# A change to a kernel

A Trainium2 kernel in raw Bass. Each change is traced through the code before it is run; then its result is given, and at the end why.

## The inputs

From the reference program:

~~~python
kernel_name = 'mk_macaron_d1_jaxref_r2_a0cfcf'
_drawn_inputs = setup_inputs
def setup_inputs(seed: int=0):
    np.random.seed(seed)
    _w = jnp.asarray
    def _L0_attn_setup():
        import jax, jax.numpy as jnp
        import numpy as np
        import math
        B, T, E = (1, 1024, 512)
        H = 16
        D = E // H
        L = 64
        key = jax.random.key(seed)
        ks = jax.random.split(key, 7)
        s = lambda fan: 1.0 / math.sqrt(fan)
        return {'hidden_states': jax.random.normal(ks[0], (B, T, E), dtype=jnp.float32), 'Wq': jax.random.normal(ks[1], (E, E), dtype=jnp.float32) * s(E), 'Wk_down': jax.random.normal(ks[2], (L, E), dtype=jnp.float32) * s(E), 'Wv_down': jax.random.normal(ks[3], (L, E), dtype=jnp.float32) * s(E), 'q_to_latent': jax.random.normal(ks[4], (H, D, L), dtype=jnp.float32) * s(D), 'v_up': jax.random.normal(ks[5], (H, L, D), dtype=jnp.float32) * s(L), 'Wout': jax.random.normal(ks[6], (E, E), dtype=jnp.float32) * s(E)}
    _L0_attn_in = _L0_attn_setup()
    def _L0_ffn_setup():
        import jax, jax.numpy as jnp
        import numpy as np
        CAPACITY_RATIO = 0.75
        key = jax.random.key(seed)
        k1, k2, k3 = jax.random.split(key, 3)
        B, L, D = (4, 4096, 512)
        x = jax.random.normal(k1, (B, L, D), dtype=jnp.float32)
        w_router = jax.random.normal(k2, (D,), dtype=jnp.float32) * 0.02
        w_block = jax.random.normal(k3, (D, D), dtype=jnp.float32) * 0.02
        return {'x': x, 'w_router': w_router, 'w_block': w_block}
    _L0_ffn_in = _L0_ffn_setup()
    _d = {'L0_attn_hidden_states': _L0_attn_in['hidden_states'], 'L0_attn_Wq': _L0_attn_in['Wq'], 'L0_attn_Wk_down': _L0_attn_in['Wk_down'], 'L0_attn_Wv_down': _L0_attn_in['Wv_down'], 'L0_attn_q_to_latent': _L0_attn_in['q_to_latent'], 'L0_attn_v_up': _L0_attn_in['v_up'], 'L0_attn_Wout': _L0_attn_in['Wout'], 'L0_ffn_w_router': _L0_ffn_in['w_router'], 'L0_ffn_w_block': _L0_ffn_in['w_block']}
    _x0 = _d['L0_attn_hidden_states']
    _d['L0_attn_hidden_states'] = jax.random.normal(jax.random.fold_in(jax.random.key(seed), 1), (8, 1024, 512), dtype=_x0.dtype)
    del _x0
    return _d
def setup_inputs(seed=0):
    import zlib
    import numpy as np
    out = dict(_drawn_inputs(seed))
    spreads = {}
    factors = {}
    for name, (base, spread) in spreads.items():
        noise = np.random.default_rng([zlib.crc32(name.encode()), seed]).standard_normal(out[name].shape)
        drawn = base * np.exp(spread * noise) if base else spread * noise
        out[name] = jnp.asarray(drawn.astype(out[name].dtype))
    for name, factor in factors.items():
        out[name] = (out[name] * factor).astype(out[name].dtype)
    return out
~~~

## The kernel

This version passes the check below. Parts that the changes do not touch are left out, as marked.

~~~python
from contextlib import ExitStack
import concourse.bass as bass
from concourse import mybir
F32 = mybir.dt.float32
F32R = mybir.dt.float32r
BF16 = mybir.dt.bfloat16
ACT = mybir.ActivationFunctionType
ALU = mybir.AluOpType
AX_X = mybir.AxisListType.X
P = 128
BANK = 512
EPS = 1e-5
CAPACITY = 0.75
FAR = -1e30
B, T, E, L, DH = 8, 1024, 512, 64, 32
HD = E
NT, NK, NQ, HQ, NC = T // P, E // P, HD // P, P // DH, T // BANK
TC = NT // NC
KEEP = max(1, int(T * CAPACITY))
SCALE = float(L) ** -0.5
SLOTS = 4
class Once:
    def __init__(self, eng):
        self.eng, self.seen = eng, {}
    def wait_ge(self, sem, value):
        if value > self.seen.get(sem.num, 0):
            self.seen[sem.num] = value
            self.eng.wait_ge(sem, value)
def width(c, j):
    return BANK - max(0, P * j - BANK * c)
def diagonal(c, j):
# ... lines 32 to 40 stand in the diff
        out += chunk
        upto = len(extra) * min(max(n + 1 - first, 0), last - first) // (last - first)
        while at < upto:
            out += extra[at]
            at += 1
    while at < len(extra):
        out += extra[at]
        at += 1
# ... lines 49 to 55 stand in the diff
        for n in range(1, TC):
            ahead = [("NO", s, b, tiles[n + 1])] if n + 1 < TC else []
            out.append(ahead + [("T", s, b, tiles[n])])
        return out
# ... lines 60 to 63 left out
    def project(b):
# ... lines 65 to 81 left out
        for g in range(NQ):
            for c in range(NC):
                out += [("K", b, g, c), ("V", b, n)] + splits[n:n + 1]
                n += 1
# ... lines 86 to 121 stand in the diff
        out = [[("O", b, i)] for i in range(TC)]
        out += [norms(2, b, 0)] + [[("O", b, i)] for i in range(TC, NT)]
        out[-1] += ([("W2", b + 2, "q")] if b + 2 < B else [])
        out += [turns(2, b, 0)[0] + norms(2, b, 1)] + turns(2, b, 0)[1:] + [[("SC", 1, b, 0)]]
# ... lines 126 to 134 left out
    sched = [("XL", 0, 0), ("XL", 0, 1)] + norms(0, 0, 0) + norms(0, 0, 1) + sum(front(0), []) + project(0)
    sched += sum(maxima(0, 0), [])
    for b in range(B):
        groups = attention(b)
        for g in range(NQ):
            chunks = groups[g]
            if g == 0 and b > 0:
                tail = ending(b - 1)
                if b + 1 < B:
                    tail.append([("XL", b + 1, 0), ("XL", b + 1, 1)])
                else:
# ... lines 146 to 152 stand in the diff
        if b + 1 < B:
            sched += project(b + 1)
            sched += weave(back(b), maxima(b + 1, 0), 1, len(back(b)))
        else:
# ... lines 157 to 163 stand in the diff
def macaron(nc, x, w_q, w_lat, w_qk, w_vu, w_out, w_router, w_block, scratch_q, scratch_o, spill_x, out):
    sched, beside = program_order()
    assert len(set(sched)) == len(sched)
    nth, counts = {}, {}
    for e in sched:
        counts[e[0]] = nth[e] = counts.get(e[0], 0) + 1
    x1_nth, load_nth = {}, {}
    for e in sched:
        if e[0] in ("O", "CB"):
# ... lines 173 to 179 stand in the diff
    before = {}
    def take(kind, first, size, count):
        ring[kind] = ring.get(kind, 0) + count
        return [first + n % size for n in range(ring[kind] - count, ring[kind])]
    for e in sched:
        k = e[0]
# ... lines 186 to 197 stand in the diff
            own = banks[e] = [6 + (k == "DEN")]
        elif (k in ("T", "SC", "SCOL") and e[1] == 0) and e[2] > 0:
            own = banks[e] = take("F", 4, 2, 1)
        elif (k in ("T", "SC", "SCOL", "F") and e[1] == 0) or (k == "T" and e[1] == 1) or k in ("LAT", "Q", "K", "V"):
            own = banks[e] = take("G", 0, 6, 1)
        elif k in ("T", "SC", "SCOL", "F", "O"):
            own = banks[e] = take("B", 4, 4, 1)
# ... lines 205 to 208 left out
        before[e] = [users[n] for n in own if n in users]
# ... lines 210 to 213 left out
    with ExitStack() as ctx:
        top = [-(-nc.sbuf_base // 32) * 32]
        def over(name, offset, shape, dt=F32):
            return nc.alloc_sbuf_tensor_at(name=name, shape=shape, dtype=dt, offset=offset)
        def sb(name, shape, dt=F32):
            size = 2 if dt == BF16 else 4
            for n in shape[1:]:
                size *= n
            offset = top[0]
            top[0] += -(-size // 32) * 32
            assert top[0] <= nc.sbuf_usable_end, (name, top[0], nc.sbuf_usable_end)
            return over(name, offset, shape, dt)
        def sem(name):
            return ctx.enter_context(nc.semaphore(name))
        x1 = sb("x1", [P, NT, E])
# ... lines 229 to 233 left out
        region = [top[0] + 32768 * n for n in range(3)]
# ... lines 235 to 237 left out
        nt_l = [over(f"nt{n}_l", region[n] + 16384, [P, NK, T], F32R) for n in range(3)]
        nt_act = [over(f"nt{n}_act", region[n], [P, NK, T]) for n in range(3)]
        prs = [over(f"pr{n}", region[n], [P, SLOTS, HQ, BANK]) for n in range(3)]
        raw_b, raw_o, raw_q = (over(f"raw_{w}", region[0] + 8192 * n, [P, NK, E]) for n, w in enumerate("boq"))
# ... lines 242 to 248 stand in the diff
        act_b = over("act_b", ht_at, [P, NT, E])
        norm = sb("norm", [P, 2, E])
        row_at = top[0]
        srow, junk = sb("srow", [P, T]), sb("junk", [P, 2, T], BF16)
        lat_h, lat_l = over("lat_h", row_at, [P, T], F32R), over("lat_l", row_at + 4096, [P, T], F32R)
        acc_sb, rden = sb("acc_sb", [P, BANK]), sb("rden", [P, BANK])
# ... lines 255 to 261 stand in the diff
        var = sb("var", [P, NT])
        rstd, nmr = sb("rstd", [P, 3, NT]), sb("nmr", [P, 3, NT])
        scol, ahead, rest = sb("scol", [P, NT]), sb("ahead", [P, NT, 3]), sb("rest", [P, NT])
        sel, gain, shift = sb("sel", [P, 2, NT]), sb("gain", [P, 2, NT]), sb("shift", [P, 2, NT])
# ... lines 266 to 272 stand in the diff
        raw_in = [sem(f"raw_in{n}") for n in range(6)]
        split, scr_out = sem("split"), sem("scr_out")
        pool_init, consts, dve_step = sem("pool_init"), sem("consts"), sem("dve_step")
        minus_ready, gx_ready = sem("minus_ready"), sem("gx_ready")
        x_in, x_sp, x_out = ([sem(f"{n}{c}") for c in range(NC)] for n in ("x_in", "x_sp", "x_out"))
        w2_in = sem("w2_in")
        row = [sem(f"row{c}") for c in range(NC)]
        var_ready, rstd_ready, nmr_ready, no_ready = sem("var_ready"), sem("rstd_ready"), sem("nmr_ready"), sem("no_ready")
# ... lines 281 to 283 left out
        f_done, gelu_ready, x1_ready = sem("f_done"), sem("gelu_ready"), sem("x1_ready")
        lat_done, lath_ready, latl_ready = sem("lat_done"), sem("lath_ready"), sem("latl_ready")
        q_done, qh_ready, ql_ready = sem("q_done"), sem("qh_ready"), sem("ql_ready")
        k_done, kh_ready, kl_ready = sem("k_done"), sem("kh_ready"), sem("kl_ready")
        v_done, v_ready = sem("v_done"), sem("v_ready")
        mx_done, mx_free, max_ready = sem("mx_done"), sem("mx_free"), sem("max_ready")
        s_done, exp_ready, mask_ready = sem("s_done"), sem("exp_ready"), sem("mask_ready")
        pv_done, ac_ready, den_done, den_free = sem("pv_done"), sem("ac_ready"), sem("den_done"), sem("den_free")
        xt_done, xt_free = sem("xt_done"), sem("xt_free")
        heads_ready, hsh_ready, hsl_ready, o_done = sem("heads_ready"), sem("hsh_ready"), sem("hsl_ready"), sem("o_done")
        def freed(e, place):
# ... lines 295 to 307 left out
            sems = {"T": tl_ready, "SC": srow_ready, "SCOL": scol_ready, "LAT": latl_ready, "Q": ql_ready, "K": kl_ready,
# ... lines 309 to 312 left out
                return nt_act[(b + 2) % 3][:, :, P * i:P * (i + 1)]
            return act_b[:, i, :].rearrange("p (k t) -> p k t", k=NK)
        def nt_of(s, b):
            n = b % 3 if s == 2 else (b + 2) % 3
# ... lines 317 to 324 stand in the diff
        block = ctx.enter_context(nc.Block())
        @block.sync
        def _(eng):
            sp = Once(eng)
# ... lines 329 to 331 left out
            for e in sched:
                k = e[0]
                if k == "XL":
                    b, c = e[1:]
                    if b == 1:
                        sp.wait_ge(x_sp[c], 16)
                        sp.wait_ge(no_ready, nth["NO", 1, 0, TC * c + TC - 1])
                    elif b > 1:
                        sp.wait_ge(x_out[c], 16 * (b - 1))
                    eng.dma_start(x1[:, TC * c:TC * (c + 1), :],
                                  x[b, rows(c), :].rearrange("(i p) e -> p i e", p=P)).then_inc(x_in[c], 16)
                    if (b, c) == (0, 1):
                        for n, (dst, src) in enumerate(raws):
# ... lines 345 to 348 left out
                            elif src is None:
                                eng.dma_start(dst[0:L, :], w_qk).then_inc(raw_in[n], 16)
                                eng.dma_start(dst[L:P, :], w_vu).then_inc(raw_in[n], 16)
# ... lines 352 to 365 left out
                elif k == "XR":
                    b, c = e[1:]
                    if b + 1 < B:
                        sp.wait_ge(x_sp[c], 16 * (b + 2))
                        sp.wait_ge(no_ready, nth["NO", 1, b + 1, TC * c + TC - 1])
                    else:
                        sp.wait_ge(x_out[c], 16 * b)
                    eng.dma_start(x1[:, TC * c:TC * (c + 1), :], spill_x[b % 2, rows(c), :].rearrange("(i p) e -> p i e", p=P)
                                  ).then_inc(x_in[c], 16)
                elif k == "OUT":
                    b, c = e[1:]
                    sp.wait_ge(x1_ready, x1_nth["CB", 1, b, TC * c + TC - 1])
                    eng.dma_start(out[b, rows(c), :].rearrange("(i p) e -> p i e", p=P), x1[:, TC * c:TC * (c + 1), :]
                                  ).then_inc(x_out[c], 16)
                elif k == "W2":
                    b, which = e[1:]
                    if which == "o":
                        sp.wait_ge(q_done, last_q * (b + 2))
                    else:
                        sp.wait_ge(o_done, last_o * (b - 1))
                    src = scratch_o if which == "o" else scratch_q
                    eng.dma_start(w2_h[:].bitcast(F32), src[0]).then_inc(w2_in, 16)
                    eng.dma_start(w2_l[:].bitcast(F32), src[1]).then_inc(w2_in, 16)
                elif k == "XT":
                    b, g, c = e[1:]
# ... lines 391 to 397 stand in the diff
        @block.gpsimd
        def _(eng):
            pool = Once(eng)
            nc.gpsimd.memset(minus_f[:], -1.0).then_inc(consts, 1)
            nc.gpsimd.memset(half[:], -0.5).then_inc(consts, 1)
# ... lines 403 to 417 stand in the diff
                k = e[0]
# ... lines 419 to 426 stand in the diff
                    pool.wait_ge(route_ready, nth["RF", f, b])
                    pool.wait_ge(no_ready, nth["NO", 2 * f, b, i])
                    nc.gpsimd.tensor_scalar(x1[:, i, :], x1[:, i, :], gain[:, f, i:i + 1], shift[:, f, i:i + 1],
                                            ALU.mult, ALU.add).then_inc(gx_ready, 1)
                elif k == "HS":
                    b, g, c = e[1:]
                    high, low = nt_of(2, b)
                    cols = slice(c * BANK, (c + 1) * BANK)
                    pool.wait_ge(hsh_ready, nth[e])
                    nc.gpsimd.tensor_tensor(low[:, g, cols], ht[:, g, cols], high[:, g, cols].bitcast(F32), ALU.subtract
# ... lines 437 to 445 stand in the diff
        def _(eng):
            act = Once(eng)
            def copy(dst, src):
                return nc.scalar.activation(dst, src, ACT.Copy)
            highs = [(wr_h, raw_r), (wb_h, raw_b), (wlat_h, raw_lat), (wkv_h, raw_kv), (w2_h, raw_o), (w2_h, raw_q)]
            for n, (dst, raw) in enumerate(highs):
                act.wait_ge(raw_in[n], 16 * (NK if n == 0 else 2 if n == 3 else 1))
                if n == 5:
# ... lines 454 to 460 stand in the diff
                if k == "NO":
                    s, b, i = e[1:]
                    act.wait_ge(nmr_ready, nth["NM", s, b, i // TC])
                    if nth[e] > 2:
                        act.wait_ge(t_done, nth[e] - 2)
                    nc.scalar.activation(norm[:, nth[e] % 2, :], x1[:, i, :], ACT.Identity, bias=nmr[:, s, i:i + 1],
                                         scale=rstd[:, s, i:i + 1]).then_inc(no_ready, 1)
                elif k == "T":
                    s, b, i = e[1:]
                    act.wait_ge(t_done, nth[e])
                    if s == 2:
                        act.wait_ge(o_done, nth["O", b, i])
                    copy(nt_of(s, b)[0][:, :, P * i:P * (i + 1)], bank(e).rearrange("p (k t) -> p k t", k=NK)
                         ).then_inc(th_ready, 1)
                elif k == "SC":
                    f, b, c = e[1:]
                    latents = b + 1 if f and b + 1 < B else b if f else b - 1
                    if latents >= 0:
                        act.wait_ge(v_done, nth["V", latents, NT - 1])
                        act.wait_ge(k_done, nth["K", latents, NQ - 1, NC - 1])
# ... lines 481 to 483 left out
                    copy(srow[:, c * BANK:(c + 1) * BANK], bank(e)).then_inc(srow_ready, 1)
                elif k == "G":
                    f, b, i = e[1:]
                    if f == 1:
                        act.wait_ge(hsl_ready, nth["HS", b, NQ - 1, NC - 1])
# ... lines 489 to 491 left out
                elif k == "LAT":
                    b, c = e[1:]
                    act.wait_ge(lat_done, nth[e])
                    act.wait_ge(route_ready, nth["RF", 0, b])
                    copy(lat_h[:, c * BANK:(c + 1) * BANK], bank(e)).then_inc(lath_ready, 1)
                elif k == "Q":
# ... lines 498 to 504 stand in the diff
                    act.wait_ge(k_done, nth[e])
                    copy(qk_of(b, g)[2][:, c * BANK:(c + 1) * BANK], bank(e)).then_inc(kh_ready, 1)
                elif k == "V":
                    act.wait_ge(v_done, nth[e])
                    copy(v_sb[:, e[2], :], bank(e)).then_inc(v_ready, 1)
                elif k == "HS":
                    b, g, c = e[1:]
                    act.wait_ge(heads_ready, nth["HE", b, NQ - 1, 0])
# ... lines 513 to 537 stand in the diff
                for k in range(n):
                    for t, (lhs, rhs) in enumerate(terms):
# ... lines 540 to 545 stand in the diff
                    pe.wait_ge(*freed(*user))
                if k == "T":
                    s, b, i = e[1:]
# ... lines 549 to 553 left out
                elif k == "SC":
                    f, b, c = e[1:]
                    pe.wait_ge(split, 2)
                    pe.wait_ge(tl_ready, nth["T", 2 * f, b, TC * (c + 1) - 1])
                    passes(bank(e), (wr_h, wr_l), nt_of(2 * f, b), NK, lambda w, n: w[:, n:n + 1].broadcast_to([P, P]),
                           lambda t, n: t[:, n, c * BANK:(c + 1) * BANK]).then_inc(sc_done, 1)
# ... lines 560 to 566 left out
                elif k == "F":
                    f, b, i = e[1:]
                    pe.wait_ge(split, 4)
                    pe.wait_ge(tl_ready, nth["T", 2 * f, b, i])
                    passes(bank(e), nt_of(2 * f, b), (wb_h, wb_l), NK, lambda t, n: t[:, n, P * i:P * (i + 1)],
                           lambda w, n: w[:, n, :]).then_inc(f_done, 1)
                elif k == "LAT":
                    b, c = e[1:]
                    pe.wait_ge(split, 6)
                    pe.wait_ge(tl_ready, nth["T", 1, b, TC * (c + 1) - 1])
                    passes(bank(e), (wlat_h, wlat_l), nt_of(1, b), NK, lambda w, n: w[:, n, :],
                           lambda t, n: t[:, n, c * BANK:(c + 1) * BANK]).then_inc(lat_done, 1)
                elif k == "Q":
# ... lines 580 to 583 left out
                    pe.wait_ge(tl_ready, nth["T", 1, b, TC * (c + 1) - 1])
                    passes(bank(e), (w2_h, w2_l), nt_of(1, b), NK, lambda w, n: w[:, n, P * g:P * (g + 1)],
                           lambda t, n: t[:, n, c * BANK:(c + 1) * BANK]).then_inc(q_done, 1)
                elif k == "K":
# ... lines 588 to 590 left out
                    passes(bank(e), (wkv_h, wkv_l), (lat_h, lat_l), 1, lambda w, n: w[0:L, P * g:P * (g + 1)],
                           lambda t, n: t[0:L, c * BANK:(c + 1) * BANK]).then_inc(k_done, 1)
                elif k == "V":
                    b, i = e[1:]
                    pe.wait_ge(latl_ready, nth["LAT", b, i // TC])
# ... lines 596 to 641 stand in the diff
                    eng.transpose(bank(e)[0:HQ * TC, 0:P], mx[:, c, :, :].rearrange("p h i -> p (h i)"), ident[:]
# ... lines 643 to 663 stand in the diff
                    pe.wait_ge(w2_in, 32 * w2_nth.get(("W2", b, "o"), len(w2_loads)))
                    pe.wait_ge(hsl_ready, nth["HS", b, NQ - 1, i // TC])
                    passes(bank(e), nt_of(2, b), (w2_h, w2_l), NK, lambda t, n: t[:, n, P * i:P * (i + 1)],
                           lambda w, n: w[:, n, :]).then_inc(o_done, 1)
        @block.vector
        def _(eng):
            dve = Once(eng)
            count, junked = [0], [0, 0]
            def step(ins):
                count[0] += 1
                ins.then_inc(dve_step, 1)
                return count[0]
# ... lines 676 to 679 left out
            def split_low(n):
                dst, raw, high = lows[n]
                dve.wait_ge(split, 2 * n + 1)
# ... lines 683 to 702 stand in the diff
                elif k == "NM":
                    s, b, c = e[1:]
                    own = slice(TC * c, TC * (c + 1))
                    dve.wait_ge(rstd_ready, nth["RS", s, b, c])
# ... lines 707 to 715 left out
                elif k == "SCOL":
                    dve.wait_ge(scol_done, nth[e])
                    nc.vector.tensor_copy(scol[:], bank(e)[:, 0:NT]).then_inc(scol_ready, 1)
                elif k == "RT":
                    f, b, i = e[1:]
                    dve.wait_ge(scol_ready, nth["SCOL", f, b])
                    dve.wait_ge(srow_ready, nth["SC", f, b, NC - 1])
                    settled()
                    here, own = P * i, scol[:, i:i + 1]
# ... lines 725 to 731 left out
                elif k == "RF":
# ... lines 733 to 742 left out
                    nc.vector.tensor_scalar(gain[:, f, :], gain[:, f, :], 1.0, None, ALU.add).then_inc(route_ready, 1)
                elif k == "CB":
# ... lines 745 to 747 left out
                    own = x1[:, i, :].rearrange("p (k t) -> p k t", k=NK)
                    nc.vector.scalar_tensor_tensor(out=own, in0=act_of(f, b, i), scalar=sel[:, f, i:i + 1], in1=own,
                                                   op0=ALU.mult, op1=ALU.add).then_inc(x1_ready, 1)
                elif k == "LAT":
# ... lines 752 to 754 left out
                    nc.vector.tensor_tensor(lat_l[:, cols], bank(e), lat_h[:, cols].bitcast(F32), ALU.subtract).then_inc(latl_ready, 1)
                elif k == "Q":
# ... lines 757 to 759 left out
                    nc.vector.tensor_tensor(low, bank(e), high.bitcast(F32), ALU.subtract).then_inc(ql_ready, 1)
                elif k == "K":
                    b, g, c = e[1:]
                    high, low = (m[:, c * BANK:(c + 1) * BANK] for m in qk_of(b, g)[2:4])
# ... lines 764 to 779 stand in the diff
                        nc.vector.tensor_copy(mx[:, 0, :, :], part[:, :, :, 0]).then_inc(max_ready, 1)
                elif k == "XT":
                    b, g, c = e[1:]
                    dve.wait_ge(xt_done, nth[e])
                    dve.wait_ge(row[1 - c], 16 * (NQ * b + g + 1 - c))
                    nc.vector.tensor_copy(mxt[:], bank(e)[0:HQ * TC, 0:P]).then_inc(xt_free, 1)
# ... lines 786 to 792 stand in the diff
                    dve.wait_ge(den_free, nth[e])
                    step(nc.vector.reciprocal(rc[:, :, 0], rden[:].rearrange("p (n r) -> p n r", r=DH)[:, :, 0]))
                    settled()
                    step(nc.vector.transpose(rden[:].rearrange("p (n r) -> p n r", r=DH), rc[:].broadcast_to([P, BANK // DH, DH])))
                    dve.wait_ge(ac_ready, nth["AC", b, g, c])
                    settled()
                    nc.vector.tensor_tensor(heads, acc_sb[:], rden[:], ALU.mult).then_inc(heads_ready, 1)
                elif k == "O":
                    b, i = e[1:]
                    dve.wait_ge(x_in[i // TC], 16 * load_nth["XR", b, i // TC])
                    dve.wait_ge(o_done, nth[e])
                    nc.vector.tensor_tensor(x1[:, i, :], bank(e), x1[:, i, :], ALU.add).then_inc(x1_ready, 1)
# ... lines 805 to 830 left out
~~~

## The check

Each version is built for the chip and then run in the instruction-level simulator with its race detector on. The run must end, and the outputs must be finite and agree with the reference within bounds. A version can fail by a data race, a semaphore race, a deadlock, NaN or inf, wrong values, a read of memory that it has not written, or a refusal by the build. The simulator fills memory that was never written with NaN and refuses most reads of bytes that still belong to an earlier tile.

## Change 1, to the kernel above

~~~diff
--- before.py
+++ after.py
@@ -32,9 +32,27 @@
     return j >= TC * c
 def key_width(i, n):
     return min(BANK, P * (i + 1) - BANK * n)
-def blocks_of(c):
-    tiles = list(reversed(range(TC * c, TC * (c + 1))))
-    return [(i, n) for n in range(c + 1) for i in tiles]
+SCORES = [[(1, 0)], [(1, 1)], [(1, 2)], [(1, 3)], [(1, 4)], [(1, 5), (1, 7)], [(1, 6), (0, 2)], [(0, 0)], [(0, 1), (0, 3)]]
+MAXIMA = [[(7, 0)], [(6, 0)], [(5, 0)], [(4, 0)], [(7, 1)], [(6, 1), (4, 1)], [(5, 1), (1, 0)], [(3, 0)], [(2, 0), (0, 0)]]
+ADDED = [[(1, 0)], [(1, 1)], [(1, 2)], [(1, 3)], [(1, 4)], [(1, 5), (1, 7)], [(1, 6)], [(0, 0), (0, 2)], [(0, 1), (0, 3)]]
+UNITS = len(SCORES)
+LAST = {1: 6, 0: 8}
+LAST_TILE = {1: 6, 0: 3}
+UNIT_OF = {seg: u for u, segs in enumerate(SCORES) for seg in segs}
+def score_parts(u):
+    at, out = 0, []
+    for c, j in SCORES[u]:
+        out.append((c, j, at, width(c, j)))
+        at += width(c, j)
+    assert at == BANK
+    return out
+def max_parts(u):
+    at, out = 0, []
+    for i, n in MAXIMA[u]:
+        out.append((i, n, at, key_width(i, n)))
+        at += key_width(i, n)
+    assert at == BANK
+    return out
 def weave(main, extra, first, last):
     out, at = [], 0
     for n, chunk in enumerate(main):
@@ -49,7 +67,7 @@
     return out
 def program_order():
     def norms(s, b, c):
-        return [("ST", s, b, c), ("RS", s, b, c), ("NM", s, b, c)]
+        return [("ST", s, b, i) for i in range(TC * c, TC * (c + 1))] + [("VA", s, b, c), ("RS", s, b, c), ("NM", s, b, c)]
     def turns(s, b, c):
         tiles = list(range(TC * c, TC * (c + 1)))
         out = [[("NO", s, b, tiles[0]), ("NO", s, b, tiles[1]), ("T", s, b, tiles[0])]]
@@ -86,36 +104,41 @@
         return out
     def maxima(b, g):
         out = []
-        for c in (1, 0):
-            out += [[("MX", b, g, i, n, 0), ("MX", b, g, i, n, 1)] for i, n in blocks_of(c)]
-            out += [[("MC", b, g, c), ("XT", b, g, c)]]
+        for u in range(UNITS):
+            out.append([("MX", b, g, u, 0), ("MX", b, g, u, 1)])
+            out += [[("MC", b, g, c), ("XT", b, g, c)] for c in range(NC) if LAST[c] == u]
         return out
     def attention(b):
-        steps = [(g, c, j) for g in range(NQ) for c in (1, 0) for j in range(TC * (c + 1))]
+        units = [(g, u) for g in range(NQ) for u in range(UNITS)]
         groups = [[] for _ in range(NQ)]
         def combined(n, p):
-            g, c, j = steps[n]
-            out = [("S", b, g, c, j, p)]
-            return out + ([("MX", b, g + 1, *blocks_of(c)[j], 1 - p)] if g + 1 < NQ else [])
+            g, u = units[n]
+            if g + 1 < NQ:
+                return [("S", b, g, u, p), ("MX", b, g + 1, u, 1 - p)]
+            return [("S", b, g, u, 0), ("S", b, g, u, 1)] if p == 0 else []
+        def closes(n):
+            g, u = units[n]
+            return [(b, g + 1, c) for c in range(NC) if LAST[c] == u] if g + 1 < NQ else []
+        def gathered(n):
+            return [("MC", *e) for e in closes(n)]
         def turned(n):
-            g, c, j = steps[n]
-            return [("XT", b, g + 1, c)] if g + 1 < NQ and j == TC * (c + 1) - 1 else []
-        def gathered(n):
-            g, c, j = steps[n]
-            return [("MC", b, g + 1, c)] if turned(n) else []
+            return [("XT", *e) for e in closes(n)]
         def mask(n):
-            return [("AM", b, *steps[n])] if diagonal(*steps[n][1:]) else []
+            g, u = units[n]
+            return [("AM", b, g, c, j) for c, j in SCORES[u] if diagonal(c, j)]
+        def added(n, add, then):
+            g, u = units[n]
+            out = [(add, b, g, c, j) for c, j in ADDED[u]]
+            return out + [(then, b, g, c) for c in range(NC) if LAST[c] == u]
         def values(n):
-            g, c, j = steps[n]
-            return [("PV", b, g, c, j)] + ([("AC", b, g, c)] if j == TC * (c + 1) - 1 else [])
+            return added(n, "PV", "AC")
         def sums(n):
-            g, c, j = steps[n]
-            return [("DEN", b, g, c, j)] + ([("HE", b, g, c)] if j == TC * (c + 1) - 1 else [])
-        for n in range(len(steps)):
-            g = steps[n][0]
+            return added(n, "DEN", "HE")
+        for n in range(len(units)):
+            g = units[n][0]
             groups[g].append(combined(n, 0) + (values(n - 2) if n >= 2 else []))
             groups[g].append(combined(n, 1) + mask(n) + gathered(n) + (turned(n - 1) if n else []) + (sums(n - 2) if n >= 2 else []))
-        last = len(steps) - 1
+        last = len(units) - 1
         groups[-1].append(values(last - 1) + sums(last - 1) + values(last) + sums(last))
         return groups
     def back(b):
@@ -146,7 +169,7 @@
                     tail.append([("XR", b, 0), ("XR", b, 1)])
                 chunks = [weave(chunks, tail, 0, len(chunks) // 2)]
             if g == 2 and b + 1 < B:
-                chunks = chunks[:2] + [norms(0, b + 1, 0)] + chunks[2:4] + [norms(0, b + 1, 1)] + chunks[4:]
+                chunks = [weave(chunks, [[e] for c in range(NC) for e in norms(0, b + 1, c)], 0, len(chunks))]
             if g == NQ - 1 and b + 1 < B:
                 chunks = [weave(chunks, front(b + 1), 0, len(chunks) - 2)]
             sched += sum(chunks, [])
@@ -157,7 +180,7 @@
             sched += [("HS", b, g, c) for c in range(NC) for g in range(NQ)] + sum(back(b), []) + sum(ending(b), [])
     beside, taken = {}, set()
     for e, after in zip(sched, sched[1:]):
-        if e not in taken and after[0] == "MX" and (e[0] == "S" or e[:5] == after[:5]):
+        if e not in taken and e[0] in ("S", "MX") and after[0] in ("S", "MX") and (e[0] != after[0] or e[:4] == after[:4]):
             beside[e] = after
             taken.add(after)
     return sched, beside
@@ -173,7 +196,7 @@
             x1_nth[e] = len(x1_nth) + 1
         if e[0] in ("XL", "XR"):
             load_nth[e] = 1 + sum(1 for o in load_nth if o[2] == e[2])
-    steps = [e[1:5] for e in sched if e[0] == "S" and e[5] == 0]
+    steps = [e[1:4] for e in sched if e[0] == "S" and e[4] == 0]
     step_nth = {e: n for n, e in enumerate(steps)}
     beside_of = {m: e for e, m in beside.items()}
     banks, users, ring = {}, {}, {}
@@ -186,12 +209,8 @@
         if e in beside_of:
             continue
         if k in ("S", "MX"):
-            alone = k == "MX" or e not in beside
-            own = take("N", 0, 4, 4 if e in beside else 2) if alone else take("A", 0, 6, 4)
-            if e in beside:
-                banks[e], banks[beside[e]] = own[1::2], own[0::2]
-            else:
-                banks[e] = own
+            own = take("N", 0, 4, 4) if k == beside[e][0] else take("A", 0, 6, 4)
+            banks[e], banks[beside[e]] = own[1::2], own[0::2]
         elif k == "XT":
             own = banks[e] = take("N", 0, 4, 1) if e[2] == 0 else take("A", 0, 6, 1)
         elif k in ("PV", "DEN"):
@@ -242,7 +261,7 @@
         raw_lat = over("raw_lat", region[0] + 24576, [P, NK, P])
         raw_kv = over("raw_kv", region[0] + 26624, [P, HD])
         raw_r = over("raw_r", region[0] + 28672, [P, NK])
-        minus_f = over("minus_f", region[0] + 28704, [P, P])
+        minus_f = over("minus_f", region[0] + 28704, [P, 1])
         v_sb = sb("v_sb", [P, NT, HD])
         ht_at = top[0]
         ht = sb("ht", [P, NQ, T])
@@ -255,7 +274,7 @@
         rc = sb("rc", [P, BANK // DH, 1])
         earlier = sb("earlier", [P, P], BF16)
         ident = sb("ident", [P, P])
-        ident_b, mask_b = sb("ident_b", [P, P], BF16), sb("mask_b", [P, P], BF16)
+        mask_b = sb("mask_b", [P, BANK], BF16)
         ones = sb("ones", [P, DH])
         half = sb("half", [P, NT])
         stats, mv = sb("stats", [P, NT, 6]), sb("mv", [P, NT, 2])
@@ -266,7 +285,7 @@
         part = sb("part", [P, HQ, TC, NC])
         mx = sb("mx", [P, NC, HQ, TC])
         mxt = sb("mxt", [HQ * TC, P], F32R)
-        mrow, minus = sb("mrow", [P, T], F32R), sb("minus", [P, P], F32R)
+        mrow, minus = sb("mrow", [P, T], F32R), sb("minus", [P, 1], F32R)
         psum = ctx.enter_context(nc.psum_tensor("psum", [P, 8 * BANK], F32))
         def bank(e, place=0):
             return psum[:, BANK * banks[e][place]:BANK * (banks[e][place] + 1)]
@@ -317,8 +336,11 @@
             return nt_h[n], nt_l[n]
         def qk_of(b, g):
             return parts[(b + g // 2) % 3][4 * (g % 2):4 * (g % 2) + 4]
-        def pr_of(b, g, c, j):
-            return prs[(b + 2) % 3][:, step_nth[b, g, c, j] % SLOTS, :, :]
+        def pr_of(b, g, u):
+            return prs[(b + 2) % 3][:, step_nth[b, g, u] % SLOTS, :, :]
+        def exps_of(b, g, c, j):
+            at, w = next((at, w) for *seg, at, w in score_parts(UNIT_OF[c, j]) if seg == [c, j])
+            return pr_of(b, g, UNIT_OF[c, j])[:, :, at:at + w], w
         w2_loads = [e for e in sched if e[0] == "W2"]
         w2_nth = {e: n + 1 for n, e in enumerate(w2_loads)}
         last_q, last_o = NQ * NC, NT
@@ -391,7 +413,7 @@
                     sp.wait_ge(xt_free, nth[e])
                     if g or b:
                         was = (b, g - 1) if g else (b - 1, NQ - 1)
-                        sp.wait_ge(s_done, nth["S", *was, c, TC * (c + 1) - 1, 1])
+                        sp.wait_ge(s_done, nth["S", *was, LAST[c], 1])
                     eng.dma_start(mrow[0:P:DH, BANK * c:BANK * (c + 1)].bitcast(F32), mxt[:].bitcast(F32)).then_inc(row[c], 16)
             for c in range(NC):
                 sp.wait_ge(x_out[c], 16 * B)
@@ -403,15 +425,13 @@
             nc.gpsimd.memset(ones[:], 1.0).then_inc(consts, 1)
             nc.gpsimd.memset(ahead[:], 0.0).then_inc(consts, 1)
             nc.gpsimd.memset(ident[:], 0.0).then_inc(pool_init, 1)
-            nc.gpsimd.memset(ident_b[:], 0.0).then_inc(pool_init, 1)
             nc.gpsimd.memset(mask_b[:], 0.0).then_inc(pool_init, 1)
             nc.gpsimd.memset(earlier[:], 1.0).then_inc(pool_init, 1)
-            pool.wait_ge(pool_init, 4)
-            for m in (ident, ident_b):
-                nc.gpsimd.affine_select(out=m[:], in_=m[:], compare_op=ALU.not_equal, fill=1.0, base=0,
-                                        pattern=[[-1, P]], channel_multiplier=1).then_inc(consts, 1)
-            nc.gpsimd.affine_select(out=mask_b[:], in_=mask_b[:], compare_op=ALU.is_ge, fill=FAR, base=0,
+            pool.wait_ge(pool_init, 3)
+            nc.gpsimd.affine_select(out=ident[:], in_=ident[:], compare_op=ALU.not_equal, fill=1.0, base=0,
                                     pattern=[[-1, P]], channel_multiplier=1).then_inc(consts, 1)
+            nc.gpsimd.affine_select(out=mask_b[:], in_=mask_b[:], compare_op=ALU.is_ge, fill=FAR, base=BANK - P,
+                                    pattern=[[-1, BANK]], channel_multiplier=1).then_inc(consts, 1)
             nc.gpsimd.affine_select(out=earlier[:], in_=earlier[:], compare_op=ALU.is_gt, fill=0.0, base=0,
                                     pattern=[[-1, P]], channel_multiplier=1).then_inc(consts, 1)
             for e in sched:
@@ -419,8 +439,8 @@
                 if k == "RS":
                     s, b, c = e[1:]
                     own = slice(TC * c, TC * (c + 1))
-                    pool.wait_ge(consts, 8)
-                    pool.wait_ge(var_ready, nth["ST", s, b, c])
+                    pool.wait_ge(consts, 7)
+                    pool.wait_ge(var_ready, nth["VA", s, b, c])
                     nc.gpsimd.tensor_tensor(rstd[:, s, own], var[:, own], half[:, own], ALU.pow).then_inc(rstd_ready, 1)
                 elif k == "GX":
                     f, b, i = e[1:]
@@ -437,9 +457,8 @@
                                             ).then_inc(hsl_ready, 1)
                 elif k == "AM":
                     b, g, c, j = e[1:]
-                    w = width(c, j)
-                    pool.wait_ge(exp_ready, 2 * nth["S", b, g, c, j, 1])
-                    tri = pr_of(b, g, c, j)[:, :, BANK - w:BANK - w + P]
+                    pool.wait_ge(exp_ready, 2 * nth["S", b, g, UNIT_OF[c, j], 1])
+                    tri = exps_of(b, g, c, j)[0][:, :, 0:P]
                     nc.gpsimd.affine_select(out=tri, in_=tri, compare_op=ALU.is_ge, fill=0.0, base=0,
                                             pattern=[[0, HQ], [1, P]], channel_multiplier=-1).then_inc(mask_ready, 1)
         @block.scalar
@@ -454,7 +473,7 @@
                     act.wait_ge(scr_out, 32)
                 copy(dst[:], raw[:]).then_inc(split, 1)
                 act.wait_ge(split, 2 * n + 2)
-            act.wait_ge(consts, 8)
+            act.wait_ge(consts, 7)
             copy(minus[:], minus_f[:]).then_inc(minus_ready, 1)
             for e in sched:
                 k = e[0]
@@ -498,7 +517,7 @@
                     b, g, c = e[1:]
                     act.wait_ge(q_done, nth[e])
                     if b:
-                        act.wait_ge(den_done, nth["DEN", b - 1, NQ - 1, 0, TC - 1])
+                        act.wait_ge(den_done, nth["DEN", b - 1, NQ - 1, 0, LAST_TILE[0]])
                     copy(qk_of(b, g)[0][:, c * BANK:(c + 1) * BANK], bank(e)).then_inc(qh_ready, 1)
                 elif k == "K":
                     b, g, c = e[1:]
@@ -513,25 +532,26 @@
                     act.wait_ge(q_done, nth["Q", min(b + 1, B - 1), NQ - 1, NC - 1])
                     copy(nt_of(2, b)[0][:, g, c * BANK:(c + 1) * BANK], ht[:, g, c * BANK:(c + 1) * BANK]).then_inc(hsh_ready, 1)
                 elif k == "S":
-                    b, g, c, j, p = e[1:]
-                    w, n = width(c, j), step_nth[e[1:5]]
+                    b, g, u, p = e[1:]
+                    n = step_nth[b, g, u]
                     act.wait_ge(s_done, nth[e])
                     if n >= SLOTS:
-                        act.wait_ge(den_done, nth["DEN", *steps[n - SLOTS]])
-                    if (g, c, j) == (0, 1, 0) and b:
+                        was = steps[n - SLOTS]
+                        act.wait_ge(den_done, max(nth["DEN", *was[0:2], *seg] for seg in SCORES[was[2]]))
+                    if (g, u) == (0, 0) and b:
                         act.wait_ge(f_done, nth["F", 1, b - 1, NT - 1])
                     for place in range(2):
-                        nc.scalar.activation(pr_of(b, g, c, j)[:, 2 * p + place, BANK - w:BANK], bank(e, place)[:, BANK - w:BANK],
-                                             ACT.Exp, scale=SCALE).then_inc(exp_ready, 1)
+                        nc.scalar.activation(pr_of(b, g, u)[:, 2 * p + place, :], bank(e, place), ACT.Exp, scale=SCALE
+                                             ).then_inc(exp_ready, 1)
                 elif k == "AC":
-                    act.wait_ge(pv_done, nth["PV", *e[1:4], TC * (e[3] + 1) - 1])
+                    act.wait_ge(pv_done, nth["PV", *e[1:4], LAST_TILE[e[3]]])
                     if nth[e] > 1:
                         act.wait_ge(heads_ready, nth[e] - 1)
                     copy(acc_sb[:], bank(("PV", *e[1:4], 0))).then_inc(ac_ready, 1)
         @block.tensor
         def _(eng):
             pe = Once(eng)
-            pe.wait_ge(consts, 8)
+            pe.wait_ge(consts, 7)
             pe.wait_ge(minus_ready, 1)
             def passes(o, a, b, n, a_cols, b_cols):
                 terms = [(a[0], b[0]), (a[0], b[1]), (a[1], b[0])]
@@ -540,6 +560,31 @@
                         m = eng.matmul(o, a_cols(lhs, k), b_cols(rhs, k), start=(k == 0 and t == 0),
                                        stop=(k == n - 1 and t == 2))
                 return m
+            def scores_pass(e, n, place, t):
+                b, g, u, p = e[1:]
+                c, j, at, w = score_parts(u)[n]
+                q_h, q_l, k_h, k_l = qk_of(b, g)
+                row_at = DH * (2 * p + place)
+                own, queries = slice(row_at, row_at + DH), slice(BANK * (c + 1) - w, BANK * (c + 1))
+                o = bank(e, place)[:, at:at + w]
+                if t < 3:
+                    eng.matmul(o, (k_h, k_h, k_l)[t][own, P * j:P * (j + 1)], (q_h, q_l, q_h)[t][own, queries],
+                               start=(t == 0), stop=False, skip_group_check=True)
+                else:
+                    m = eng.matmul(o, minus[row_at:row_at + 1, :].broadcast_to([1, P]), mrow[row_at:row_at + 1, queries],
+                                   start=False, stop=True, skip_group_check=True)
+                    if place == 1 and at + w == BANK:
+                        m.then_inc(s_done, 1)
+            def maxima_pass(e, n, place, t):
+                b, g, u, p = e[1:]
+                i, block, at, w = max_parts(u)[n]
+                q_h, q_l, k_h, k_l = qk_of(b, g)
+                own = slice(DH * (2 * p + place), DH * (2 * p + place + 1))
+                m = eng.matmul(bank(e, place)[:, at:at + w], (q_h, q_h, q_l)[t][own, P * i:P * (i + 1)],
+                               (k_h, k_l, k_h)[t][own, BANK * block:BANK * block + w], start=(t == 0), stop=(t == 2),
+                               skip_group_check=True)
+                if t == 2 and place == 1 and at + w == BANK:
+                    m.then_inc(mx_done, 1)
             for e in sched:
                 k = e[0]
                 for user in before.get(e, ()):
@@ -596,46 +641,23 @@
                     passes(bank(e), (lat_h, lat_l), (wkv_h, wkv_l), 1, lambda t, n: t[L:P, P * i:P * (i + 1)],
                            lambda w, n: w[L:P, :]).then_inc(v_done, 1)
                 elif k in ("S", "MX") and e not in beside_of:
-                    scores = e if k == "S" else None
-                    maxima = [m for m in (None if k == "S" else e, beside.get(e)) if m]
-                    if scores:
-                        pe.wait_ge(row[e[3]], 16 * (NQ * e[1] + e[2] + 1))
-                    for b, g, i, n, p in (m[1:] for m in maxima):
-                        pe.wait_ge(kl_ready, nth["K", b, g, n])
-                        pe.wait_ge(ql_ready, nth["Q", b, g, i // TC])
-                    for t in range(4 if scores else 3):
-                        if scores:
-                            b, g, c, j, p = scores[1:]
-                            q_h, q_l, k_h, k_l = qk_of(b, g)
-                            w = width(c, j)
-                            queries = slice(BANK * (c + 1) - w, BANK * (c + 1))
-                            for place in range(2):
-                                at = DH * (2 * p + place)
-                                lhs = minus[at:at + 1, :] if t == 3 else (k_h, k_h, k_l)[t][at:at + DH, P * j:P * (j + 1)]
-                                rhs = mrow[at:at + 1, queries] if t == 3 else (q_h, q_l, q_h)[t][at:at + DH, queries]
-                                s = eng.matmul(bank(scores, place)[:, BANK - w:BANK], lhs, rhs, start=(t == 0), stop=(t == 3),
-                                               skip_group_check=True)
-                        for m in maxima if t < 3 else ():
-                            b, g, i, n, p = m[1:]
-                            q_h, q_l, k_h, k_l = qk_of(b, g)
-                            w = key_width(i, n)
-                            for place in range(2):
-                                own = slice(DH * (2 * p + place), DH * (2 * p + place + 1))
-                                x = eng.matmul(bank(m, place)[:, 0:w], (q_h, q_h, q_l)[t][own, P * i:P * (i + 1)],
-                                               (k_h, k_l, k_h)[t][own, BANK * n:BANK * n + w], start=(t == 0),
-                                               stop=(t == 2 and n < i // TC), skip_group_check=True)
-                            if t == 2 and n < i // TC:
-                                x.then_inc(mx_done, 1)
-                    if scores:
-                        s.then_inc(s_done, 1)
-                    for m in maxima:
-                        b, g, i, n, p = m[1:]
-                        if n == i // TC:
-                            w = key_width(i, n)
-                            for place in range(2):
-                                x = eng.matmul(bank(m, place)[:, w - P:w], ident_b[:], mask_b[:], start=False, stop=True,
-                                               skip_group_check=True)
-                            x.then_inc(mx_done, 1)
+                    pair = (e, beside[e])
+                    for kind, b, g, u, p in pair:
+                        if kind == "S":
+                            for c, j in SCORES[u]:
+                                pe.wait_ge(row[c], 16 * (NQ * b + g + 1))
+                        else:
+                            for i, n in MAXIMA[u]:
+                                pe.wait_ge(kl_ready, nth["K", b, g, n])
+                                pe.wait_ge(ql_ready, nth["Q", b, g, i // TC])
+                    for t in range(4):
+                        for n in range(len(SCORES[e[3]])):
+                            for m in pair:
+                                for place in range(2):
+                                    if m[0] == "S":
+                                        scores_pass(m, n, place, t)
+                                    elif t < 3:
+                                        maxima_pass(m, n, place, t)
                 elif k == "XT":
                     b, g, c = e[1:]
                     pe.wait_ge(max_ready, nth["MC", b, g, c])
@@ -643,21 +665,21 @@
                                   ).then_inc(xt_done, 1)
                 elif k == "PV":
                     b, g, c, j = e[1:]
-                    w, own = width(c, j), pr_of(b, g, c, j)
-                    pe.wait_ge(exp_ready, 2 * nth["S", b, g, c, j, 1])
+                    own, w = exps_of(b, g, c, j)
+                    pe.wait_ge(exp_ready, 2 * nth["S", b, g, UNIT_OF[c, j], 1])
                     if diagonal(c, j):
                         pe.wait_ge(mask_ready, nth["AM", b, g, c, j])
                     pe.wait_ge(v_ready, nth["V", b, NT - 1])
                     for h in range(HQ):
                         m = eng.matmul(bank(e)[h * DH:(h + 1) * DH, BANK - w:BANK], v_sb[:, j, P * g + DH * h:P * g + DH * (h + 1)],
-                                       own[:, h, BANK - w:BANK], start=(j == 0), stop=(j == TC * (c + 1) - 1), skip_group_check=True)
+                                       own[:, h, :], start=(j == 0), stop=(j == LAST_TILE[c]), skip_group_check=True)
                     m.then_inc(pv_done, 1)
                 elif k == "DEN":
                     b, g, c, j = e[1:]
-                    w, own = width(c, j), pr_of(b, g, c, j)
+                    own, w = exps_of(b, g, c, j)
                     for h in range(HQ):
-                        m = eng.matmul(bank(e)[h * DH:(h + 1) * DH, BANK - w:BANK], ones[:], own[:, h, BANK - w:BANK],
-                                       start=(j == 0), stop=(j == TC * (c + 1) - 1), skip_group_check=True)
+                        m = eng.matmul(bank(e)[h * DH:(h + 1) * DH, BANK - w:BANK], ones[:], own[:, h, :],
+                                       start=(j == 0), stop=(j == LAST_TILE[c]), skip_group_check=True)
                     m.then_inc(den_done, 1)
                 elif k == "O":
                     b, i = e[1:]
@@ -683,20 +705,21 @@
                 nc.vector.tensor_tensor(dst[:], raw[:], high[:].bitcast(F32), ALU.subtract).then_inc(split, 1)
             for n in range(len(lows)):
                 split_low(n)
-            dve.wait_ge(consts, 8)
+            dve.wait_ge(consts, 7)
             for e in sched:
                 k = e[0]
                 if k == "ST":
+                    s, b, i = e[1:]
+                    if s == 0:
+                        dve.wait_ge(x_in[i // TC], 16 * load_nth["XL", b, i // TC])
+                    else:
+                        dve.wait_ge(x1_ready, x1_nth[("CB", 0, b, i) if s == 1 else ("O", b, i)])
+                    step(nc.vector.bn_stats(stats[:, i, :], x1[:, i, :]))
+                elif k == "VA":
                     s, b, c = e[1:]
-                    tiles, own = range(TC * c, TC * (c + 1)), slice(TC * c, TC * (c + 1))
-                    if s == 0:
-                        dve.wait_ge(x_in[c], 16 * load_nth["XL", b, c])
-                    else:
-                        dve.wait_ge(x1_ready, x1_nth[("CB", 0, b, TC * c + TC - 1) if s == 1 else ("O", b, TC * c + TC - 1)])
-                    for i in tiles:
-                        step(nc.vector.bn_stats(stats[:, i, :], x1[:, i, :]))
+                    own = slice(TC * c, TC * (c + 1))
                     settled()
-                    for i in tiles:
+                    for i in range(TC * c, TC * (c + 1)):
                         step(nc.vector.bn_aggr(mv[:, i, :], stats[:, i, :]))
                     settled()
                     nc.vector.tensor_scalar(var[:, own], mv[:, own, 1], EPS, None, ALU.add).then_inc(var_ready, 1)
@@ -764,16 +787,23 @@
                     dve.wait_ge(kh_ready, nth[e])
                     nc.vector.tensor_tensor(low, bank(e), high.bitcast(F32), ALU.subtract).then_inc(kl_ready, 1)
                 elif k == "MX":
-                    b, g, i, n, p = e[1:]
+                    b, g, u, p = e[1:]
                     dve.wait_ge(mx_done, nth[e])
-                    if nth["MC", b, g, i // TC] > 1:
-                        dve.wait_ge(max_ready, nth["MC", b, g, i // TC] - 1)
+                    for c in sorted({i // TC for i, n in MAXIMA[u]}):
+                        if nth["MC", b, g, c] > 1:
+                            dve.wait_ge(max_ready, nth["MC", b, g, c] - 1)
                     for place in range(2):
-                        h = 2 * p + place
-                        nc.vector.tensor_reduce(part[:, h, i % TC, n:n + 1], bank(e, place)[:, 0:key_width(i, n)], AX_X, ALU.max).then_inc(mx_free, 1)
+                        for i, n, at, w in max_parts(u):
+                            top_of, scores = part[:, 2 * p + place, i % TC, n:n + 1], bank(e, place)[:, at:at + w]
+                            if n < i // TC:
+                                m = nc.vector.tensor_reduce(top_of, scores, AX_X, ALU.max)
+                            else:
+                                m = nc.vector.tensor_tensor_reduce(scores, scores, mask_b[:, BANK - w:BANK], 1.0, FAR,
+                                                                   ALU.add, ALU.max, top_of)
+                        m.then_inc(mx_free, 1)
                 elif k == "MC":
                     b, g, c = e[1:]
-                    dve.wait_ge(mx_free, 2 * max(nth["MX", b, g, TC * c, c, p] for p in range(2)))
+                    dve.wait_ge(mx_free, 2 * max(nth["MX", b, g, LAST[c], p] for p in range(2)))
                     if c:
                         nc.vector.tensor_reduce(mx[:, 1, :, :], part[:], AX_X, ALU.max).then_inc(max_ready, 1)
                     else:
@@ -786,7 +816,7 @@
                 elif k == "HE":
                     b, g, c = e[1:]
                     heads = ht[:, g, c * BANK:(c + 1) * BANK]
-                    dve.wait_ge(den_done, nth["DEN", b, g, c, TC * (c + 1) - 1])
+                    dve.wait_ge(den_done, nth["DEN", b, g, c, LAST_TILE[c]])
                     if nth[e] > 1:
                         dve.wait_ge(heads_ready, nth[e] - 1)
                     nc.vector.transpose(rden[:], bank(("DEN", b, g, c, 0))).then_inc(den_free, 1)
~~~

### Trace

1. The hunks, in order.
 - `blocks_of` gives way to `SCORES`, `MAXIMA`, `ADDED`, `LAST`, `LAST_TILE`, `UNIT_OF`, `score_parts` and `max_parts`: nine units, each filling one 512-column bank.
 - `norms` yields per-tile `ST` plus `VA`.
 - `maxima` and `attention` run over units; S and MX tuples become `(kind, b, g, u, p)`.
 - The g == 2 weave and the `beside` rule change; `steps` is keyed by unit.
 - Bank allotment: each S or MX now has a partner, so rings N or A give 4 banks.
 - `minus_f`, `minus` shrink to [P, 1]; `ident_b` goes; `mask_b` widens to [P, 512]; `consts` ends at 7.
 - `pr_of`, `exps_of`, and the row-DMA wait use units.
 - Pool: memset and affine_select lists, `RS` on `VA`, `AM`.
 - Act: `Q`, `S`, `AC` waits.
 - PE: `scores_pass`, `maxima_pass`, paired issue, PV and DEN flags.
 - DVE: `ST`, `VA`, `MX` (now `tensor_tensor_reduce` on the diagonal), `MC`, `HE`.

2. Do the units fill 512 columns? Score widths for c=1 are 512 for j=0..4, then 384, 256, 128. Unit 5 is 384+128, unit 6 is 256+256 with (0,2), unit 7 is 512, unit 8 is 384+128. Key widths: unit 5 has (6,1)=384 and (4,1)=128; unit 6 has (5,1)=256 and (1,0)=256; unit 8 has (2,0)=384 and (0,0)=128. Both `assert at == BANK` lines hold. List lengths are 1,1,1,1,1,2,2,1,2 in both tables, so `range(len(SCORES[e[3]]))` indexes both members of a pair validly.

3. Does every S and MX get a partner? In `maxima` the two MX of a unit are adjacent and share `e[:4]`. In groups 0 to 2 `S(p)` is followed by `MX(1-p)`; in group 3 `S(u,0)` by `S(u,1)`. Chunks stay whole under `weave`, since extras are added after `out += chunk`. `taken` stops an MX that already is a partner from pairing forward. `banks[beside[e]]` therefore finds its key.

4. Count for `consts`: memsets to `minus_f`, `half`, `ones`, `ahead` give 4, and three affine_selects give 3, in all 7, which equals each new wait. `pool_init` has three memsets and a wait for 3. No printed line of the new version uses `ident_b`. The mask with base 384 and pattern -1 keeps k ≤ p+384, so `mask_b[:, BANK - w:BANK]` masks exactly the last 128 columns' upper triangle.

5. Space: `mask_b` goes from 256 to 1024 bytes per partition, `ident_b` frees 256, and `minus` goes from 512 to 32 after padding. Net growth is 768 - 256 - 480 = 32 bytes. A total cannot be formed from the printed lines, and this growth is small.

6. Operands of the new reduce: `scores` is fp32 PSUM as input and output, `mask_b` is SBUF, and `top_of` is an SBUF column. One tensor input comes from PSUM, which the Trainium skill's PSUM page permits, and the 4-byte PSUM write is permitted too. `minus[row_at:row_at + 1, :].broadcast_to([1, P])` resembles the step-0 stationary form of the SC branch.

7. PV order: c=1 adds j = 0,1,2,3,4,5,7,6 with stop at 6; c=0 adds 0,2,1,3 with stop at 3. The first, j=0, covers 512 columns. (0,2)'s exponentials come from unit 6 but are added with unit 7, at trip 9; its slot is needed by unit 10, and act waits for the largest DEN number over `SCORES[was[2]]`. DEN of trip 9 precedes S of trip 10 on the PE. The slot hand-over is ordered.

8. Two segments in one bank: does the second start disturb the first? `maxima_pass` runs t outermost and uses `start=(t == 0)` for each segment. In unit 5, per place: t=0 on columns 0..383 with start, t=0 on 384..511 with start, then t=1 on 0..383 without. The Trainium skill's page on PSUM says a first-in-group matmul clears the written bits over the whole 2 KiB bank in the quadrants written. So the second start clears segment 0's bits, and t=1 on segment 0 overwrites the high×high product instead of adding. t=2 then adds. That loses the main term in two-segment units, for scores as well as maxima. This would yield finite wrong maxima and scores, if the run gets that far to an output.

9. The MX waits on DVE. The lines are `for c in sorted({i // TC for i, n in MAXIMA[u]}):` and `dve.wait_ge(max_ready, nth["MC", b, g, c] - 1)` if that number exceeds 1. First group, b=0, g=0: `maxima` puts `MC(0,0,1)` after unit 6 (`LAST[1] == 6`) and `MC(0,0,0)` after unit 8. Hence nth of `MC(0,0,1)` is 1 and of `MC(0,0,0)` is 2.
 - Units 0 to 5: all tiles have i ≥ 4, c=1, number 1, so no wait.
 - Unit 6: `MAXIMA[6] = [(5, 1), (1, 0)]`, so c takes 0 and 1. For c=0 the number is 2, so DVE waits for `max_ready` ≥ 1.

10. Who raises `max_ready` to 1? Only the MC branch on DVE, `nc.vector.tensor_reduce(mx[:, 1, :, :], part[:], AX_X, ALU.max).then_inc(max_ready, 1)`, and its first execution is `MC(0,0,1)`. In sched that event follows `MX(0,0,6,0)` and `MX(0,0,6,1)`. DVE runs `for e in sched` in that order, so it stands at MX unit 6 waiting for an increment that its own later instruction makes. `Once` does not drop the wait: `seen` for `max_ready` is 0 and 1 > 0. `max_ready` is a fresh semaphore and no printed line of another engine raises it. DVE never moves on.

11. Was the wait merely excessive, with safe data behind it? `part[:, h, i % TC, n]` for (1,0) is slot 1, column 0, the same cell as (5,0) from unit 2, which `MC(0,0,1)` has yet to read. The wait guards a genuine overwrite; the unit table places c=0's tile before c=1's collection. In the old order all of c=1 and its MC came first, so the same expression was satisfiable.

12. Does the stall reach everything? `XT(0,0,1)` on the PE waits `max_ready` ≥ 1, the row DMA waits for XT, and every S waits on `row[c]`. No engine can make progress past the first maxima; the sync queue's final `x_out` waits are never met.

13. Remaining places. `VA` waits through `settled()` after the `ST` steps; x1 waits per tile keep `x1_nth` order. For `MX`, only the last segment per place increments `mx_free`, so two increments per MX match `2 * max(...)` in MC.

14. Ranking. The written-bit loss of step 8 begins in unit 5, but shows only in an output comparison. The hang of steps 9 and 10 is met in unit 6 of the very first maxima, on every schedule, before any output is stored. The build has no printed reason to refuse. The forecast is a deadlock: DVE waiting at MX unit 6 of b=0, g=0 for `max_ready` to reach 1.

Verdict before the run: it deadlocks (chance of passing: 2 in 100).

### Result

The version deadlocked.

~~~text
DeadlockException: Deadlock detected!
simulate(): machine quiescent with 41 timeline(s) still parked — deadlock:
  core 0 I-1607: parked on SemWait { wait: SyncWait { sync_type: semaphore, id: 151, ant_name: Some("s_done"), wait_mode: sem_ge_imm, wait_value: Some(1), wait_reg: None }, receive_overhead_ns: 8 }
  core 0 I-168: parked on SemWait { wait: SyncWait { sync_type: semaphore, id: 159, ant_name: Some("xt_free"), wait_mode: sem_ge_imm, wait_value: Some(1), wait_reg: None }, receive_overhead_ns: 0 }
  core 0 I-27505: parked on SemWait { wait: SyncWait { sync_type: semaphore, id: 150, ant_name: Some("max_ready"), wait_mode: sem_ge_imm, wait_value: Some(1), wait_reg: None }, receive_overhead_ns: 7 }
[cut]
~~~

## Trying a fix

Steps 9 to 11 found this: the parked `max_ready` ≥ 1 is the wait of MX unit 6 for `MC(0,0,1)`; `xt_free` and `s_done` hang behind it. Chunk 0 needs its own `part` column, plus a wait on the previous group. Step 8's second start is mended too. The message is cut.

~~~diff
--- before.py
+++ after.py
@@ -283,5 +283,5 @@
         scol, ahead, rest = sb("scol", [P, NT]), sb("ahead", [P, NT, 3]), sb("rest", [P, NT])
         sel, gain, shift = sb("sel", [P, 2, NT]), sb("gain", [P, 2, NT]), sb("shift", [P, 2, NT])
-        part = sb("part", [P, HQ, TC, NC])
+        part = sb("part", [P, HQ, TC, NC + 1])
         mx = sb("mx", [P, NC, HQ, TC])
         mxt = sb("mxt", [HQ * TC, P], F32R)
@@ -570,5 +570,5 @@
                 if t < 3:
                     eng.matmul(o, (k_h, k_h, k_l)[t][own, P * j:P * (j + 1)], (q_h, q_l, q_h)[t][own, queries],
-                               start=(t == 0), stop=False, skip_group_check=True)
+                               start=(t == 0 and at == 0), stop=False, skip_group_check=True)
                 else:
                     m = eng.matmul(o, minus[row_at:row_at + 1, :].broadcast_to([1, P]), mrow[row_at:row_at + 1, queries],
@@ -582,5 +582,5 @@
                 own = slice(DH * (2 * p + place), DH * (2 * p + place + 1))
                 m = eng.matmul(bank(e, place)[:, at:at + w], (q_h, q_h, q_l)[t][own, P * i:P * (i + 1)],
-                               (k_h, k_l, k_h)[t][own, BANK * block:BANK * block + w], start=(t == 0), stop=(t == 2),
+                               (k_h, k_l, k_h)[t][own, BANK * block:BANK * block + w], start=(t == 0 and at == 0), stop=(t == 2),
                                skip_group_check=True)
                 if t == 2 and place == 1 and at + w == BANK:
@@ -790,10 +790,10 @@
                     b, g, u, p = e[1:]
                     dve.wait_ge(mx_done, nth[e])
-                    for c in sorted({i // TC for i, n in MAXIMA[u]}):
-                        if nth["MC", b, g, c] > 1:
-                            dve.wait_ge(max_ready, nth["MC", b, g, c] - 1)
+                    if nth["MC", b, g, 1] > 1:
+                        dve.wait_ge(max_ready, nth["MC", b, g, 1] - 1)
                     for place in range(2):
                         for i, n, at, w in max_parts(u):
-                            top_of, scores = part[:, 2 * p + place, i % TC, n:n + 1], bank(e, place)[:, at:at + w]
+                            column = n if i >= TC else NC
+                            top_of, scores = part[:, 2 * p + place, i % TC, column:column + 1], bank(e, place)[:, at:at + w]
                             if n < i // TC:
                                 m = nc.vector.tensor_reduce(top_of, scores, AX_X, ALU.max)
@@ -806,7 +806,7 @@
                     dve.wait_ge(mx_free, 2 * max(nth["MX", b, g, LAST[c], p] for p in range(2)))
                     if c:
-                        nc.vector.tensor_reduce(mx[:, 1, :, :], part[:], AX_X, ALU.max).then_inc(max_ready, 1)
+                        nc.vector.tensor_reduce(mx[:, 1, :, :], part[:, :, :, 0:NC], AX_X, ALU.max).then_inc(max_ready, 1)
                     else:
-                        nc.vector.tensor_copy(mx[:, 0, :, :], part[:, :, :, 0]).then_inc(max_ready, 1)
+                        nc.vector.tensor_copy(mx[:, 0, :, :], part[:, :, :, NC]).then_inc(max_ready, 1)
                 elif k == "XT":
                     b, g, c = e[1:]
~~~

Each MX now waits only for the previous group's two collections, which precede it in `sched`, and (1, 0) no longer shares a cell with (5, 0). One start per bank leaves the first segment's bits set, while the second finds its own clear and overwrites. `part` grows by 64 bytes per partition, against a total that cannot be formed. A hidden fault in left-out bank hand-overs is the larger risk. Chance of passing: 77 in 100.

The patched version passed the check.

The run confirms that the hang is gone and that the outputs agree with the reference; the patched version was not run on a chip. It cures the fault and keeps the units, at 64 more bytes per partition. "Each MX now waits only" is inexact: each also waits for `mx_done`, and the first group's have no `max_ready` wait. The `start` edits, made in both passes, and the `part` column were not tested alone.

## Why change 1 failed

The deciding rule comes from the code: an in-order stream cannot wait for an increment that it issues later. The passing kernel's similar wait held because `for c in (1, 0)` put c=1's collection before any c=0 block.

The second fault has its own rule, from the Trainium skill's PSUM page: of several groups open in one bank and quadrant, on disjoint columns, only the first matmul issued there may carry the start flag. Before the change each of these banks held one segment.

A chip would hang as well, by the code; not run.

The trace in hindsight. The verdict before the run was right. Steps 9 and 10 decided it, and step 11 rightly found that the wait guarded a real overwrite, which is why the patched version separates the cells as well as changing the wait. Step 13 rested on left-out lines for `settled()`. The second fault, step 8's `start` for each segment of one bank, is by the code met in unit 5, before the hang in unit 6, but the run ended before any output could be compared. The patched version does not have it. That it alone would give wrong values is not run, though the PSUM rule on clearing a whole bank's written bits supports it.

To carry over. When work is reordered, number the collections in the new order and check that no wait's count needs an increment that the waiting engine itself issues later, or that hangs on such an increment; if the wait guarded shared cells, find what protects them once it is loosened.
